# A change to a kernel

A Trainium2 kernel in raw Bass. Each change is traced through the code before it is run; then its result is given, and at the end why.

## The inputs

From the reference program:

~~~python
kernel_name = 'mk_macaron_d1_jaxref_r8_edc369'
_drawn_inputs = setup_inputs
def setup_inputs(seed: int=0):
    np.random.seed(seed)
    _w = jnp.asarray
    def _L0_attn_setup():
        import jax, jax.numpy as jnp
        import numpy as np
        D_MODEL = 128
        NUM_HEADS = 16
        B, S = (1, 512)
        key = jax.random.key(seed)
        kx, kq, kk, kv, ko = jax.random.split(key, 5)
        std = (1.0 / D_MODEL) ** 0.5
        def trunc(k):
            return std * jax.random.truncated_normal(k, -3.0, 3.0, (D_MODEL, D_MODEL), dtype=jnp.float32)
        return {'x': jax.random.normal(kx, (B, S, D_MODEL), dtype=jnp.float32), 'W_Q': trunc(kq), 'W_K': trunc(kk), 'W_V': trunc(kv), 'W_O': trunc(ko)}
    _L0_attn_in = _L0_attn_setup()
    def _L0_ffn_setup():
        import jax, jax.numpy as jnp
        import numpy as np
        NUM_EXPERTS = 8
        TOP_K = 2
        def _swiglu(x, w1, w2, w3):
            return jax.nn.silu(x @ w1) * (x @ w3) @ w2
        key = jax.random.key(seed)
        ks = jax.random.split(key, 9)
        B, S, D, H, E = (1, 128, 128, 128, NUM_EXPERTS)
        std = 0.02
        return {'x': jax.random.normal(ks[0], (B, S, D), jnp.float32), 'router_w': jax.random.normal(ks[1], (D, E), jnp.float32) * std, 'expert_bias': jnp.zeros((E,), jnp.float32), 'w1': jax.random.normal(ks[2], (E, D, H), jnp.float32) * std, 'w2': jax.random.normal(ks[3], (E, H, D), jnp.float32) * std, 'w3': jax.random.normal(ks[4], (E, D, H), jnp.float32) * std, 'sw1': jax.random.normal(ks[5], (D, H), jnp.float32) * std, 'sw2': jax.random.normal(ks[6], (H, D), jnp.float32) * std, 'sw3': jax.random.normal(ks[7], (D, H), jnp.float32) * std}
    _L0_ffn_in = _L0_ffn_setup()
    _d = {'L0_attn_x': _L0_attn_in['x'], 'L0_attn_W_Q': _L0_attn_in['W_Q'], 'L0_attn_W_K': _L0_attn_in['W_K'], 'L0_attn_W_V': _L0_attn_in['W_V'], 'L0_attn_W_O': _L0_attn_in['W_O'], 'L0_ffn_router_w': _L0_ffn_in['router_w'], 'L0_ffn_expert_bias': _L0_ffn_in['expert_bias'], 'L0_ffn_w1': _L0_ffn_in['w1'], 'L0_ffn_w2': _L0_ffn_in['w2'], 'L0_ffn_w3': _L0_ffn_in['w3'], 'L0_ffn_sw1': _L0_ffn_in['sw1'], 'L0_ffn_sw2': _L0_ffn_in['sw2'], 'L0_ffn_sw3': _L0_ffn_in['sw3']}
    _x0 = _d['L0_attn_x']
    _d['L0_attn_x'] = jax.random.normal(jax.random.fold_in(jax.random.key(seed), 1), (32, 256, 128), dtype=_x0.dtype)
    del _x0
    return _d
def setup_inputs(seed=0):
    import zlib
    import numpy as np
    out = dict(_drawn_inputs(seed))
    spreads = {'L0_ffn_expert_bias': (0.0, 0.8)}
    factors = {'L0_ffn_router_w': 8.0,
     'L0_ffn_w1': 8.0,
     'L0_ffn_w2': 8.0,
     'L0_ffn_w3': 8.0,
     'L0_ffn_sw1': 8.0,
     'L0_ffn_sw2': 8.0,
     'L0_ffn_sw3': 8.0}
    for name, (base, spread) in spreads.items():
        noise = np.random.default_rng([zlib.crc32(name.encode()), seed]).standard_normal(out[name].shape)
        drawn = base * np.exp(spread * noise) if base else spread * noise
        out[name] = jnp.asarray(drawn.astype(out[name].dtype))
    for name, factor in factors.items():
        out[name] = (out[name] * factor).astype(out[name].dtype)
    return out
~~~

## The kernel

This version passes the check below. Parts that the changes do not touch are left out, as marked.

~~~python
from contextlib import ExitStack
import concourse.bass as bass
from concourse import mybir
ALU = mybir.AluOpType
ACT = mybir.ActivationFunctionType
AX = mybir.AxisListType
F32 = mybir.dt.float32
F16 = mybir.dt.float16
BF16 = mybir.dt.bfloat16
P = 128
SEQ = 256
TILES = 4
CHUNK = TILES * P
CHUNKS = 32 * SEQ // CHUNK
EXPERTS = 8
STEPS = EXPERTS + 1
LAG = 3
LN_EPS = 1e-5
HEADS = 16
HEAD = P // HEADS
GROUPS = 4
ROWS = P // GROUPS
MAX_ROW = 3 * HEAD
# ... lines 24 to 49 stand in the diff
    if not isinstance(value, int) or value > 0:
        eng.wait_ge(sem, value)
LN_STEPS = 2 * TILES
def chunk_rows(x, c):
    first = (c - CHUNKS if isinstance(c, int) and c >= CHUNKS else c) * TILES
    return lambda t: x[:, first + t, :]
def norm_stats(dve, nc, c, rows, buf, step, scaled):
    base = c * LN_STEPS
    wait_count(dve, scaled, c)
    for t in range(TILES):
        nc.vector.bn_stats(buf["stats"][:, t, :], rows(t)).then_inc(step, 1)
    dve.wait_ge(step, base + TILES)
    nc.vector.memset(buf["spare"][:, :], 0.0)
    for t in range(TILES):
        nc.vector.bn_aggr(buf["moments"][:, t, :], buf["stats"][:, t, :]).then_inc(step, 1)
def norm_root(pool, nc, c, buf, step, rooted):
    pool.wait_ge(step, (c + 1) * LN_STEPS)
    nc.gpsimd.tensor_tensor(buf["var_eps"][:, :], buf["moments"][:, :, 1], buf["eps"][:, :], ALU.add).then_inc(rooted, 1)
# ... lines 68 to 72 left out
        last = nc.vector.tensor_scalar(buf["xn"][:, t, :], rows(t), buf["moments"][:, t, 0:1],
                                       buf["rstd"][:, t:t + 1], ALU.subtract, ALU.mult)
    last.then_inc(scaled, 1)
WEIGHTS = ("w1", "w3", "w2", "router", "attn")
class WeightPreparation:
    def __init__(self, nc, ctx, consts, w, ffn, attn, bias, router):
        def sb(name, shape, dt):
            return ctx.enter_context(nc.sbuf_tensor(name, shape, dt))
        def sem(name):
            return ctx.enter_context(nc.semaphore(name))
        self.nc, self.consts, self.w = nc, consts, w
        self.ffn, self.attn, self.bias, self.router = ffn, attn, bias, router
        self.raw = {n: sb(f"raw_{n}", [P, STEPS, P], F32) for n in ("w1", "w3", "w2")}
        self.raw["router"] = sb("raw_router", [P, EXPERTS], F32)
# ... lines 87 to 92 left out
        self.pool_tables, self.dve_tables, self.attn_turned = sem("pool_tables"), sem("dve_tables"), sem("attn_turned")
# ... lines 94 to 98 left out
    def load(self, sp):
        for n in ("w1", "w3", "w2"):
            shared, routed = self.ffn[n]
            sp.dma_start(self.raw[n][:, 0, :], shared).then_inc(self.loaded[n], DMA)
            sp.dma_start(self.raw[n][:, 1:STEPS, :], routed.rearrange("e d h -> d e h")).then_inc(self.loaded[n], DMA)
            if n == "w1":
                sp.dma_start(self.raw["router"][:, :], self.router).then_inc(self.loaded["router"], DMA)
                sp.dma_start(self.consts["bias"][:, :],
                             self.bias.rearrange("(a e) -> a e", a=1).to_broadcast([P, EXPERTS])
                             ).then_inc(self.bias_loaded, DMA)
        for i, n in enumerate(self.attn):
            sp.dma_start(self.raw["attn"][:, i, :], self.attn[n]).then_inc(self.loaded["attn"], DMA)
    def loads(self, name):
        return {"router": 1, "attn": len(self.attn)}.get(name, 2) * DMA
    def pool_consts(self, pool):
        nc, consts = self.nc, self.consts
# ... lines 115 to 118 left out
        nc.gpsimd.affine_select(out=consts["causal"][:, :], in_=self.zeros[:, :], compare_op=ALU.is_ge, fill=-FAR,
                                base=0, pattern=[[-1, P]], channel_multiplier=1).then_inc(self.pool_tables, 1)
        nc.gpsimd.memset(consts["eps"][:, :], LN_EPS).then_inc(self.pool_tables, 1)
        nc.gpsimd.memset(consts["power"][:, :], -0.5).then_inc(self.pool_tables, 1)
        for e in range(EXPERTS):
            nc.gpsimd.memset(consts["order"][:, e:e + 1], float(EXPERTS - e)).then_inc(self.pool_tables, 1)
    def wait_pool_tables(self, eng):
        eng.wait_ge(self.pool_tables, 3 + EXPERTS)
    def dve_consts(self, dve):
        nc, consts = self.nc, self.consts
        dve.wait_ge(self.ident_done, 1)
# ... lines 130 to 142 stand in the diff
            last = self.nc.tensor.transpose(bank[:, i * P:(i + 1) * P], self.raw["attn"][:, i, :],
                                            self.consts["ident"][:, :])
        last.then_inc(self.attn_turned, 1)
    def high(self, act, name, bank=None):
        if name == "attn":
            act.wait_ge(self.attn_turned, 1)
            src = bank[:, :].rearrange("p (i n) -> p i n", n=P)
        else:
            act.wait_ge(self.loaded[name], self.loads(name))
            src = self.view(name)
        self.nc.scalar.activation(self.part(name, "hi"), src, ACT.Copy).then_inc(self.hi_done[name], 1)
    def low(self, eng, engine, name, bank=None):
        eng.wait_ge(self.hi_done[name], 1)
        src = bank[:, :].rearrange("p (i n) -> p i n", n=P) if name == "attn" else self.view(name)
        engine.tensor_tensor(self.part(name, "lo"), src, self.part(name, "hi"),
# ... lines 158 to 164 stand in the diff
        def bank(name):
# ... lines 166 to 243 stand in the diff
                    elif step == 2:
                        dve.wait_ge(expd_done, c + 1)
                    else:
                        dve.wait_ge(gate_step, c * GATE_STEPS + step)
# ... lines 248 to 426 stand in the diff
                    for i, (hs, ws) in enumerate(pairs):
                        last = nc.tensor.matmul(y[:, tile], hs[k][:, tile], ws[:, e, :],
                                                start=(e == 0 and t == 0 and i == 0),
# ... lines 430 to 515 stand in the diff
                n, k = c * STEPS + e, e % 3
# ... lines 517 to 526 stand in the diff
                prepare.wait_pool_tables(pool)
            if not made:
                norm_root(pool, nc, 0, buf, ln_step, ln_rooted)
            if prepare:
# ... lines 531 to 537 stand in the diff
    for name, low_place in (("sel_q", 2), ("sel_k", 1)):
        table = consts[name][:, :, :].rearrange("p g (j r) -> p g j r", r=ROWS)
        for place in range(ROWS // HEAD):
            for first in (0, half):
                dst = table[:, first:first + half, :, place * HEAD:(place + 1) * HEAD]
                if place == MAX_ROW // HEAD:
                    nc.vector.tensor_scalar(dst, ident[:, first:first + half, :, :], 0.0, None,
                                            ALU.mult).then_inc(done, 1)
                else:
                    src = half - first if place == low_place else first
                    nc.vector.tensor_copy(dst, ident[:, src:src + half, :, :]).then_inc(done, 1)
    nc.vector.tensor_reduce(consts["max_row"][:, :], consts["ident"][:, MAX_ROW:P:ROWS], AX.X,
                            ALU.add).then_inc(done, 1)
# ... lines 551 to 555 left out
SHIFT = {n: -2 if n == "x" else -1 if n in ("m00", "m01") or n[0] in "qkQKv" else 1 if n in ("o10", "o11", "y1", "z1")
# ... lines 557 to 561 left out
def job_at(c, name):
    if isinstance(c, int):
        turn = c + SHIFT[name]
# ... lines 565 to 568 left out
def attention_phase(nc, x, consts, w, norms):
    with ExitStack() as ctx:
        def sb(name, shape, dt):
            return ctx.enter_context(nc.sbuf_tensor(f"{name}_at", shape, dt))
        def bank(name):
            return ctx.enter_context(nc.psum_tensor(f"{name}_at", [P, CHUNK], F32))
        def sem(name):
            return ctx.enter_context(nc.semaphore(f"{name}_at"))
        ident, ident16 = consts["ident"], consts["ident16"]
        buf, xn = norms, norms["xn"]
        ln_step, ln_rooted, ln_done = norms["step"], norms["rooted"], norms["done"]
        norm0 = CHUNKS
        xt_hi, xt_lo = norms["xt_hi"][0], norms["xt_lo"][0]
# ... lines 582 to 599 left out
        xhi_done, qkhi_done, yhi_done, inv_done = (sem(n) for n in ("xhi_done", "qkhi_done", "yhi_done", "inv_done"))
# ... lines 601 to 612 left out
        def unit_ahead(c, slot, b, j):
            at = b * UNITS + j + UNITS + 1
            later, at = divmod(at, 2 * UNITS)
# ... lines 616 to 802 left out
            def norm(c):
                if isinstance(c, int) and c >= CHUNKS:
                    wait_taken(dve, c - CHUNKS, "z1")
                norm_stats(dve, nc, norm0 + c, chunk_rows(x, c), buf, ln_step, ln_done)
# ... lines 807 to 885 left out
        def _(act):
            def job(c, slot, name):
# ... lines 888 to 896 left out
                src, done = take(act, c, name)
# ... lines 898 to 927 left out
            def turn(c, slot):
# ... lines 929 to 947 left out
        def _(pool):
# ... lines 949 to 957 left out
            def turn(c, slot):
# ... lines 959 to 963 left out
            run_chunks(turn)
def macaron_kernel(nc, L0_attn_x, L0_attn_W_Q, L0_attn_W_K, L0_attn_W_V, L0_attn_W_O, L0_ffn_router_w,
                   L0_ffn_expert_bias, L0_ffn_w1, L0_ffn_w2, L0_ffn_w3, L0_ffn_sw1, L0_ffn_sw2, L0_ffn_sw3, out):
    with ExitStack() as ctx:
        def sb(name, shape, dt):
            return ctx.enter_context(nc.sbuf_tensor(name, shape, dt))
        x = sb("x", [P, CHUNKS * TILES, P], F32)
        consts = {
            "ident": sb("ident", [P, P], F32), "ident16": sb("ident16", [P, P], F16),
            "ident_b": sb("ident_b", [P, P], BF16), "causal": sb("causal", [P, P], BF16),
# ... lines 974 to 980 stand in the diff
        w = {f"{n}_{part}": sb(f"{n}_{part}", [P, STEPS, P], F16)
             for n in ("w1", "w3", "w2") for part in ("hi", "lo")}
        for part in ("hi", "lo"):
            w["router_" + part] = sb("router_" + part, [P, EXPERTS], F16)
            w["attn_" + part] = sb("attn_" + part, [P, 4, P], F16)
        ffn = {"w1": (L0_ffn_sw1, L0_ffn_w1), "w3": (L0_ffn_sw3, L0_ffn_w3), "w2": (L0_ffn_sw2, L0_ffn_w2)}
        attn = {"wq": L0_attn_W_Q, "wk": L0_attn_W_K, "wv": L0_attn_W_V, "wo": L0_attn_W_O}
        x_dram = L0_attn_x.rearrange("b s d -> (b s) d")
        out_dram = out.rearrange("b s d -> (b s) d")
        norms = {
            "stats": sb("stats", [P, TILES, 6], F32), "moments": sb("moments", [P, TILES, 2], F32),
# ... lines 992 to 1007 stand in the diff
def kernel(**inputs):
    import numpy as _np
    import concourse.bacc as _bacc
    from concourse import mybir as _mybir
    from concourse.bass_utils import run_bass_kernel_spmd as _run
    nc = _bacc.Bacc("TRN2", target_bir_lowering=False, num_devices=1)
    arrays, args = {}, []
    for name in _INS:
        a = _np.ascontiguousarray(inputs[name])
        arrays[f"in_{name}_dram"] = a
        args.append(nc.dram_tensor(f"in_{name}_dram", a.shape, _mybir.dt.from_np(a.dtype), kind="ExternalInput").ap())
# ... lines 1019 to 1025 left out
~~~

## The check

Each version is built for the chip and then run in the instruction-level simulator with its race detector on. The run must end, and the outputs must be finite and agree with the reference within bounds. A version can fail by a data race, a semaphore race, a deadlock, NaN or inf, wrong values, a read of memory that it has not written, or a refusal by the build. The simulator fills memory that was never written with NaN and refuses most reads of bytes that still belong to an earlier tile.

## Change 1, to the kernel above

~~~diff
--- before.py
+++ after.py
@@ -24,26 +24,17 @@
 SCALE = float(HEAD) ** -0.5
 UNITS = 4
 FAR = 1e30
-GATE_PLACES = (0, 0, 0, 0, 0, 0, 0, 2, 2, 4, 5, 7, 7, 9, 10, 12, 13, 15, 16)
-GATE_STEPS = 21
+GATE_STEPS = 19
+GATE_PLACES = (2, 2, 2, 4, 6, 8, 10, 12, 14, 16) + (GATE_STEPS,) * (2 * STEPS - 9)
+GATE_PLACES_FIRST = (0, 0) + (GATE_STEPS,) * (2 * STEPS - 1)
+GATES_BEGIN = (7, 1)
+X_AHEAD = 6
 DMA = 16
-def run_pairs(eng, chunk):
-    chunk(0, 0)
-    chunk(1, 1)
-    with eng.Fori(1, CHUNKS // 2 - 1) as pair:
-        chunk(pair * 2, 0)
-        chunk(pair * 2 + 1, 1)
-    chunk(CHUNKS - 2, 0)
-    chunk(CHUNKS - 1, 1)
 def run_chunks(chunk):
     for c in range(CHUNKS):
         chunk(c, c % 2)
 def is_first(c):
     return isinstance(c, int) and c == 0
-def is_second(c):
-    return isinstance(c, int) and c == 1
-def is_last(c):
-    return isinstance(c, int) and c == CHUNKS - 1
 def exists(c):
     return not isinstance(c, int) or 0 <= c < CHUNKS
 def wait_count(eng, sem, value):
@@ -130,13 +121,8 @@
         ident = consts["ident"]
         nc.vector.tensor_copy(consts["ident16"][:, :], ident[:, :]).then_inc(self.dve_tables, 1)
         nc.vector.tensor_copy(consts["ident_b"][:, :], ident[:, :]).then_inc(self.dve_tables, 1)
-        K = 2 * EXPERTS
-        nc.vector.tensor_tensor(consts["select_gate"][:, :, :],
-                                ident[0:K, 0:EXPERTS].unsqueeze(2).to_broadcast([K, EXPERTS, P]),
-                                ident[0:K, EXPERTS:K].unsqueeze(2).to_broadcast([K, EXPERTS, P]),
-                                ALU.add).then_inc(self.dve_tables, 1)
     def wait_dve_tables(self, eng):
-        eng.wait_ge(self.dve_tables, 3)
+        eng.wait_ge(self.dve_tables, 2)
     def turn_attn(self, pe, bank):
         pe.wait_ge(self.loaded["attn"], self.loads("attn"))
         for i in range(len(self.attn)):
@@ -158,7 +144,7 @@
                              ALU.subtract).then_inc(self.lo_done[name], 1)
     def wait_split(self, eng, name):
         eng.wait_ge(self.lo_done[name], 1)
-def ffn_phase(nc, x, consts, w, norms, phase, x_dram, out, prepare=None):
+def ffn_phase(nc, x, consts, w, norms, phase, x_dram, out, gates_dram, prepare=None):
     with ExitStack() as ctx:
         def sb(name, shape, dt):
             return ctx.enter_context(nc.sbuf_tensor(f"{name}_{phase}", shape, dt))
@@ -166,78 +152,100 @@
             return ctx.enter_context(nc.psum_tensor(f"{name}_{phase}", [P, CHUNK], F32))
         def sem(name):
             return ctx.enter_context(nc.semaphore(f"{name}_{phase}"))
-        ident, select_gate = consts["ident"], consts["select_gate"]
+        ident = consts["ident"]
         buf, xn = norms, norms["xn"]
         ln_step, ln_rooted, ln_done = norms["step"], norms["rooted"], norms["done"]
-        xt_hi, xt_lo = norms["xt_hi"], norms["xt_lo"]
         norm0 = 2 * CHUNKS * phase
         made = 1 if phase > 0 else 0
         more = 1 if out is None else 0
-        silu = [sb(f"silu{s}", [P, CHUNK], F32) for s in range(2)]
-        prod = sb("prod", [P, CHUNK], F32)
+        def turned(c):
+            return (c + 2 * (1 - made)) % 3
+        xt_hi, xt_lo = norms["xt_hi"], norms["xt_lo"]
+        silu_shared = sb("silu_shared", [P, CHUNK], F32)
+        prod = [sb(f"prod{s}", [P, CHUNK], F32) for s in range(2)]
         h = [sb(f"h{s}", [P, CHUNK], F32) for s in range(3)]
         h_hi = [sb(f"h_hi{s}", [P, CHUNK], F16) for s in range(3)]
         h_lo = [sb(f"h_lo{s}", [P, CHUNK], F16) for s in range(3)]
-        gate_t = [sb(f"gate_t{s}", [2 * EXPERTS, CHUNK], F16) for s in range(2)]
-        g = {n: sb(n, [P, TILES, EXPERTS], F32) for n in
-             ("shifted", "expd", "score", "biased", "hit", "rank", "first", "rest", "second", "gate")}
+        gate_wide = [sb(f"gate_wide{s}", [P, EXPERTS, CHUNK], F32) for s in range(2)]
+        gate_rows = sb("gate_rows", [EXPERTS * TILES, P], F32)
+        g = {n: sb(n, [P, TILES, EXPERTS], F32) for n in ("shifted", "first", "chosen")}
+        gate = sb("gate", [P, EXPERTS, TILES], F32)
         top = {n: sb(n, [P, TILES], F32) for n in ("peak", "total", "inverse", "best1", "who1", "best2", "who2")}
-        gate_parts = sb("gate_parts", [P, TILES, 2 * EXPERTS], F16)
         a_bank = [bank(f"a{s}") for s in range(2)]
         b_bank = [bank(f"b{s}") for s in range(2)]
-        gate_bank, r_bank = bank("gate_b"), bank("r_b")
+        turn_bank, r_bank = bank("turn"), bank("r_b")
         y_bank = [bank(f"y_b{s}") for s in range(2)]
-        logits = r_bank[:, 0:TILES * EXPERTS].rearrange("p (t e) -> p t e", e=EXPERTS)
-        gate_tp = r_bank[0:2 * EXPERTS, 256:512].bitcast(F16)
+        for i, n in enumerate(("logits", "expd", "score", "biased", "hit", "rank", "rest", "second")):
+            g[n] = r_bank[:, i * TILES * EXPERTS:(i + 1) * TILES * EXPERTS].rearrange("p (t e) -> p t e", e=EXPERTS)
+        logits = g["logits"]
+        gate_tp = r_bank[0:EXPERTS * TILES, 256:256 + P]
         x_loaded = [sem(f"x_loaded{s}") for s in range(2)]
+        gate_loaded = [sem(f"gate_loaded{e}") for e in range(EXPERTS)]
         xt_done, xhi_done, xlo_done = (sem(n) for n in ("xt_done", "xhi_done", "xlo_done"))
-        logits_done, gate_step, expd_done, gate_tp_done, gate_t_done = (
-            sem(n) for n in ("logits_done", "gate_step", "expd_done", "gate_tp_done", "gate_t_done"))
-        a_done, b_done, silu_done, prod_done, gate_b_done, h_done = (
-            sem(n) for n in ("a_done", "b_done", "silu_done", "prod_done", "gate_b_done", "h_done"))
+        logits_done, gate_step, expd_done, gate_tp_done, rows_done, rows_stored = (
+            sem(n) for n in ("logits_done", "gate_step", "expd_done", "gate_tp_done", "rows_done", "rows_stored"))
+        a_done, b_done, silu_done, prod_done, h_done = (
+            sem(n) for n in ("a_done", "b_done", "silu_done", "prod_done", "h_done"))
         hhi_done, hlo_done, w2_done, x_added, stored = (
             sem(n) for n in ("hhi_done", "hlo_done", "w2_done", "x_added", "stored"))
-        def turned_x(c, slot):
-            return y_bank[0 if is_first(c) else 1 - slot][:, :]
         block = ctx.enter_context(nc.Block())
         @block.sync
         def _(sp):
+            def load_x(c):
+                src = x_dram.rearrange("(c p) d -> p c d", p=P)
+                wait_count(sp, x_loaded[c % 2], c // 2 * DMA)
+                sp.dma_start(x[:, c * TILES:(c + 1) * TILES, :],
+                             src[:, c * TILES:(c + 1) * TILES, :]).then_inc(x_loaded[c % 2], DMA)
+            def spread_gates(c):
+                sp.wait_ge(rows_done, c + 1)
+                wait_count(sp, prod_done, (c - 1) * EXPERTS)
+                sp.dma_start(gates_dram[c % 2], gate_rows[:, :]).then_inc(rows_stored, DMA)
+                sp.wait_ge(rows_stored, (c + 1) * DMA)
+                for e in range(EXPERTS):
+                    wait_count(sp, gate_loaded[e], c * DMA)
+                    row = gates_dram[c % 2][e * TILES:(e + 1) * TILES, :].rearrange("(a t) n -> a (t n)", a=1)
+                    sp.dma_start(gate_wide[c % 2][:, e, :], row.to_broadcast([P, CHUNK])).then_inc(gate_loaded[e], DMA)
+            def store(c):
+                dst = out.rearrange("(c p) d -> p c d", p=P)
+                sp.wait_ge(x_added, c + 1)
+                sp.dma_start(dst[:, c * TILES:(c + 1) * TILES, :],
+                             x[:, c * TILES:(c + 1) * TILES, :]).then_inc(stored, DMA)
             if x_dram is not None:
-                src = x_dram.rearrange("(c p) d -> p c d", p=P)
-                for c in range(CHUNKS):
-                    if c == 1:
-                        prepare.load(sp)
-                    wait_count(sp, x_loaded[c % 2], c // 2 * DMA)
-                    sp.dma_start(x[:, c * TILES:(c + 1) * TILES, :],
-                                 src[:, c * TILES:(c + 1) * TILES, :]).then_inc(x_loaded[c % 2], DMA)
+                load_x(0)
+                prepare.load(sp)
+                for c in range(1, X_AHEAD):
+                    load_x(c)
+            for c in range(CHUNKS):
+                spread_gates(c)
+                if x_dram is not None and c + X_AHEAD < CHUNKS:
+                    load_x(c + X_AHEAD)
+                if out is not None and c > 1:
+                    store(c - 2)
             if out is not None:
-                dst = out.rearrange("(c p) d -> p c d", p=P)
-                with sp.Fori(0, CHUNKS) as c:
-                    sp.wait_ge(x_added, c + 1)
-                    sp.dma_start(dst[:, bass.ds(c * TILES, TILES), :],
-                                 x[:, bass.ds(c * TILES, TILES), :]).then_inc(stored, DMA)
+                store(CHUNKS - 2)
+                store(CHUNKS - 1)
                 sp.wait_ge(stored, CHUNKS * DMA)
         @block.vector
         def _(dve):
-            def norm(c, slot):
-                if isinstance(c, int) and c >= CHUNKS:
+            def norm(c):
+                if c >= CHUNKS:
                     dve.wait_ge(x_added, c - CHUNKS + 1)
                 elif x_dram is not None:
-                    dve.wait_ge(x_loaded[slot], ((c - slot) // 2 + 1) * DMA if isinstance(c, int)
-                                else (c - slot) * (DMA // 2) + DMA)
+                    dve.wait_ge(x_loaded[c % 2], (c // 2 + 1) * DMA)
                 norm_stats(dve, nc, norm0 + c, chunk_rows(x, c), buf, ln_step, ln_done)
             def scale(c):
                 wait_count(dve, xt_done, c - made)
                 norm_scale(dve, nc, norm0 + c, chunk_rows(x, c), buf, ln_rooted, ln_done)
-            def split_x(c, slot):
+            def split_x(c):
                 dve.wait_ge(xhi_done, c + 1 - made)
-                nc.vector.tensor_tensor(xt_lo[slot][:, :], turned_x(c, slot), xt_hi[slot][:, :],
+                nc.vector.tensor_tensor(xt_lo[turned(c)][:, :], turn_bank[:, :], xt_hi[turned(c)][:, :],
                                         ALU.subtract).then_inc(xlo_done, 1)
             def gates(c, first, last):
                 def wide(v):
                     return v[:, :].unsqueeze(2).to_broadcast([P, TILES, EXPERTS])
                 bias = consts["bias"][:, :].unsqueeze(1).to_broadcast([P, TILES, EXPERTS])
                 order = consts["order"][:, :].unsqueeze(1).to_broadcast([P, TILES, EXPERTS])
+                shifted, first_hit, chosen = (g[n][:, :, :] for n in ("shifted", "first", "chosen"))
                 for step in range(first, last):
                     if step == 0:
                         dve.wait_ge(logits_done, c + 1)
@@ -248,179 +256,170 @@
                     if step == 0:
                         done = nc.vector.tensor_reduce(top["peak"][:, :], logits, AX.X, ALU.max)
                     elif step == 1:
-                        done = nc.vector.tensor_tensor(g["shifted"][:, :, :], logits, wide(top["peak"]), ALU.subtract)
+                        done = nc.vector.tensor_tensor(shifted, logits, wide(top["peak"]), ALU.subtract)
                     elif step == 2:
-                        done = nc.vector.tensor_reduce(top["total"][:, :], g["expd"][:, :, :], AX.X, ALU.add)
+                        done = nc.vector.tensor_reduce(top["total"][:, :], g["expd"], AX.X, ALU.add)
                     elif step == 3:
                         done = nc.vector.reciprocal(top["inverse"][:, :], top["total"][:, :])
                     elif step == 4:
-                        done = nc.vector.tensor_tensor(g["score"][:, :, :], g["expd"][:, :, :], wide(top["inverse"]),
+                        done = nc.vector.tensor_tensor(g["score"], g["expd"], wide(top["inverse"]), ALU.mult)
+                    elif step == 5:
+                        done = nc.vector.tensor_tensor(g["biased"], g["score"], bias, ALU.add)
+                    elif step == 6:
+                        done = nc.vector.tensor_reduce(top["best1"][:, :], g["biased"], AX.X, ALU.max)
+                    elif step == 7:
+                        done = nc.vector.tensor_tensor(g["hit"], g["biased"], wide(top["best1"]), ALU.is_equal)
+                    elif step == 8:
+                        done = nc.vector.tensor_tensor(g["rank"], g["hit"], order, ALU.mult)
+                    elif step == 9:
+                        done = nc.vector.tensor_reduce(top["who1"][:, :], g["rank"], AX.X, ALU.max)
+                    elif step == 10:
+                        done = nc.vector.tensor_tensor(first_hit, g["rank"], wide(top["who1"]), ALU.is_equal)
+                    elif step == 11:
+                        done = nc.vector.scalar_tensor_tensor(g["rest"], first_hit, -FAR, g["biased"],
+                                                              ALU.mult, ALU.add)
+                    elif step == 12:
+                        done = nc.vector.tensor_reduce(top["best2"][:, :], g["rest"], AX.X, ALU.max)
+                    elif step == 13:
+                        done = nc.vector.tensor_tensor(g["hit"], g["rest"], wide(top["best2"]), ALU.is_equal)
+                    elif step == 14:
+                        done = nc.vector.tensor_tensor(g["rank"], g["hit"], order, ALU.mult)
+                    elif step == 15:
+                        done = nc.vector.tensor_reduce(top["who2"][:, :], g["rank"], AX.X, ALU.max)
+                    elif step == 16:
+                        done = nc.vector.tensor_tensor(g["second"], g["rank"], wide(top["who2"]), ALU.is_equal)
+                    elif step == 17:
+                        done = nc.vector.tensor_tensor(chosen, g["second"], first_hit, ALU.add)
+                    else:
+                        wait_count(dve, gate_tp_done, c)
+                        done = nc.vector.tensor_tensor(gate[:, :, :].rearrange("p e t -> p t e"), g["score"], chosen,
                                                        ALU.mult)
-                    elif step == 5:
-                        done = nc.vector.tensor_tensor(g["biased"][:, :, :], g["score"][:, :, :], bias, ALU.add)
-                    elif step == 6:
-                        done = nc.vector.tensor_reduce(top["best1"][:, :], g["biased"][:, :, :], AX.X, ALU.max)
-                    elif step == 7:
-                        done = nc.vector.tensor_tensor(g["hit"][:, :, :], g["biased"][:, :, :], wide(top["best1"]),
-                                                       ALU.is_equal)
-                    elif step == 8:
-                        done = nc.vector.tensor_tensor(g["rank"][:, :, :], g["hit"][:, :, :], order, ALU.mult)
-                    elif step == 9:
-                        done = nc.vector.tensor_reduce(top["who1"][:, :], g["rank"][:, :, :], AX.X, ALU.max)
-                    elif step == 10:
-                        done = nc.vector.tensor_tensor(g["first"][:, :, :], g["rank"][:, :, :], wide(top["who1"]),
-                                                       ALU.is_equal)
-                    elif step == 11:
-                        done = nc.vector.scalar_tensor_tensor(g["rest"][:, :, :], g["first"][:, :, :], -FAR,
-                                                              g["biased"][:, :, :], ALU.mult, ALU.add)
-                    elif step == 12:
-                        done = nc.vector.tensor_reduce(top["best2"][:, :], g["rest"][:, :, :], AX.X, ALU.max)
-                    elif step == 13:
-                        done = nc.vector.tensor_tensor(g["hit"][:, :, :], g["rest"][:, :, :], wide(top["best2"]),
-                                                       ALU.is_equal)
-                    elif step == 14:
-                        done = nc.vector.tensor_tensor(g["rank"][:, :, :], g["hit"][:, :, :], order, ALU.mult)
-                    elif step == 15:
-                        done = nc.vector.tensor_reduce(top["who2"][:, :], g["rank"][:, :, :], AX.X, ALU.max)
-                    elif step == 16:
-                        done = nc.vector.tensor_tensor(g["second"][:, :, :], g["rank"][:, :, :], wide(top["who2"]),
-                                                       ALU.is_equal)
-                    elif step == 17:
-                        done = nc.vector.tensor_tensor(g["hit"][:, :, :], g["first"][:, :, :], g["second"][:, :, :],
-                                                       ALU.add)
-                    elif step == 18:
-                        done = nc.vector.tensor_tensor(g["gate"][:, :, :], g["hit"][:, :, :], g["score"][:, :, :],
-                                                       ALU.mult)
-                    elif step == 19:
-                        wait_count(dve, gate_tp_done, c)
-                        done = nc.vector.tensor_copy(gate_parts[:, :, 0:EXPERTS], g["gate"][:, :, :])
-                    else:
-                        done = nc.vector.tensor_tensor(gate_parts[:, :, EXPERTS:2 * EXPERTS], g["gate"][:, :, :],
-                                                       gate_parts[:, :, 0:EXPERTS], ALU.subtract)
                     done.then_inc(gate_step, 1)
             def beside(c, e, place):
-                first, last = GATE_PLACES[2 * e + place], GATE_PLACES[2 * e + place + 1]
-                if not is_last(c):
-                    gates(c + 1, first, last)
-            def swiglu(c, slot, e):
-                n, k = c * STEPS + e, (slot + e) % 2
+                at = GATE_PLACES_FIRST if c == 0 else GATE_PLACES
+                if c + 1 < CHUNKS:
+                    gates(c + 1, at[2 * e + place], at[2 * e + place + 1])
+                if c + 2 < CHUNKS and (e, place) == GATES_BEGIN:
+                    gates(c + 2, 0, 2)
+            def swiglu(c, e):
+                n, k = c * STEPS + e, (c + e) % 2
                 dve.wait_ge(silu_done, n + 1)
+                if e == 0:
+                    dve.wait_ge(b_done, n + 1)
+                    wait_count(dve, hhi_done, n - 2)
+                    wait_count(dve, hlo_done, n - 2)
+                    nc.vector.tensor_tensor(h[e % 3][:, :], silu_shared[:, :], b_bank[k][:, :],
+                                            ALU.mult).then_inc(h_done, 1)
+                    return
+                gated = c * EXPERTS + e - 1
+                wait_count(dve, h_done, n - 1)
+                dve.wait_ge(gate_loaded[e - 1], (c + 1) * DMA)
+                nc.vector.tensor_tensor(prod[k][:, :], a_bank[k][:, :], gate_wide[c % 2][:, e - 1, :],
+                                        ALU.mult).then_inc(prod_done, 1)
+                beside(c, e, 0)
+                dve.wait_ge(prod_done, gated + 1)
                 dve.wait_ge(b_done, n + 1)
                 wait_count(dve, hhi_done, n - 2)
                 wait_count(dve, hlo_done, n - 2)
-                if e == 0:
-                    nc.vector.tensor_tensor(h[e % 3][:, :], silu[k][:, :], b_bank[k][:, :], ALU.mult).then_inc(prod_done, 1)
-                    return
-                gated = c * EXPERTS + e - 1
-                wait_count(dve, h_done, gated)
-                nc.vector.tensor_tensor(prod[:, :], silu[k][:, :], b_bank[k][:, :], ALU.mult).then_inc(prod_done, 1)
-                beside(c, e, 0)
-                dve.wait_ge(prod_done, n + 1)
-                dve.wait_ge(gate_b_done, gated + 1)
-                nc.vector.tensor_tensor(h[e % 3][:, :], prod[:, :], gate_bank[:, :], ALU.mult).then_inc(h_done, 1)
-            def residual(c, slot):
+                nc.vector.tensor_tensor(h[e % 3][:, :], prod[k][:, :], b_bank[k][:, :], ALU.mult).then_inc(h_done, 1)
+            def residual(c):
                 dve.wait_ge(w2_done, (c + 1) * STEPS)
-                rows = x[:, bass.ds(c * TILES, TILES), :]
-                nc.vector.scalar_tensor_tensor(rows, y_bank[slot][:, :].rearrange("p (t d) -> p t d", d=P), 0.5, rows,
+                rows = x[:, c * TILES:(c + 1) * TILES, :]
+                nc.vector.scalar_tensor_tensor(rows, y_bank[c % 2][:, :].rearrange("p (t d) -> p t d", d=P), 0.5, rows,
                                                ALU.mult, ALU.add).then_inc(x_added, 1)
-            def chunk(c, slot):
+            def chunk(c):
                 for e in range(STEPS):
-                    swiglu(c, slot, e)
-                    if e == 0 and exists(c + 1 - more):
-                        split_x(c + 1, 1 - slot)
-                    if e == 1 and exists(c + 2 - 2 * more):
-                        norm(c + 2, slot)
-                    if e == 3 and exists(c + 2 - 2 * more):
+                    swiglu(c, e)
+                    if e == 0 and c + 2 < CHUNKS + 2 * more:
+                        norm(c + 2)
+                    if e == 2 and c + 2 < CHUNKS + 2 * more:
                         scale(c + 2)
-                    if e == 5 and not is_first(c):
-                        residual(c - 1, 1 - slot)
+                    if e == 3 and c > 0:
+                        residual(c - 1)
+                    if e == 4 and c + 2 < CHUNKS + more:
+                        split_x(c + 2)
                     beside(c, e, 1)
-                    if e == 0 and not is_first(c):
-                        gates(c, GATE_PLACES[-1], GATE_STEPS)
             if prepare:
                 prepare.dve_consts(dve)
             if not made:
-                norm(0, 0)
+                norm(0)
                 scale(0)
             if prepare:
                 prepare.low(dve, nc.vector, "router")
                 prepare.low(dve, nc.vector, "w1")
             if not made:
-                split_x(0, 0)
+                split_x(0)
             if prepare:
                 prepare.low(dve, nc.vector, "w3")
                 dve.wait_ge(prepare.bias_loaded, DMA)
                 prepare.wait_pool_tables(dve)
             if not made:
-                norm(1, 1)
+                norm(1)
                 scale(1)
             gates(0, 0, GATE_STEPS)
+            split_x(1)
             if prepare:
                 prepare.low(dve, nc.vector, "attn", y_bank[1])
-            run_pairs(dve, chunk)
+            for c in range(CHUNKS):
+                chunk(c)
             if prepare:
                 select_heads(nc, consts, prepare.dve_tables)
-            residual(CHUNKS - 1, 1)
+            residual(CHUNKS - 1)
         @block.tensor
         def _(pe):
-            def turn_x(c, slot):
+            def turn_x(c):
                 pe.wait_ge(ln_done, norm0 + c + 1)
-                wait_count(pe, x_added, c - 2)
-                if is_second(c):
-                    wait_count(pe, xlo_done, 1 - made)
+                wait_count(pe, xlo_done, c - made)
                 for t in range(TILES):
-                    last = nc.tensor.transpose(turned_x(c, slot)[:, t * P:(t + 1) * P], xn[:, t, :], ident[:, :])
+                    last = nc.tensor.transpose(turn_bank[:, t * P:(t + 1) * P], xn[:, t, :], ident[:, :])
                 last.then_inc(xt_done, 1)
-            def router(c, slot):
+            def router(c):
                 wait_count(pe, xhi_done, c + 1 - made)
                 wait_count(pe, xlo_done, c + 1 - made)
-                wait_count(pe, gate_t_done, c)
+                wait_count(pe, gate_step, (c - 1) * GATE_STEPS + 2 if c else 0)
                 for t in range(TILES):
                     tile = slice(t * P, (t + 1) * P)
-                    pairs = ((xt_hi, w["router_hi"]), (xt_hi, w["router_lo"]), (xt_lo, w["router_hi"]))
+                    hi, lo = xt_hi[turned(c)], xt_lo[turned(c)]
+                    pairs = ((hi, w["router_hi"]), (hi, w["router_lo"]), (lo, w["router_hi"]))
                     for i, (xs, ws) in enumerate(pairs):
-                        last = nc.tensor.matmul(logits[:, t, :], xs[slot][:, tile], ws[:, :],
-                                                start=(i == 0), stop=(i == 2))
+                        last = nc.tensor.matmul(logits[:, t, :], xs[:, tile], ws[:, :], start=(i == 0), stop=(i == 2))
                 last.then_inc(logits_done, 1)
             def turn_gates(c):
                 pe.wait_ge(gate_step, (c + 1) * GATE_STEPS)
-                for t in range(TILES):
-                    last = nc.tensor.transpose(gate_tp[:, t * P:(t + 1) * P], gate_parts[:, t, :],
-                                               consts["ident16"][:, :])
-                last.then_inc(gate_tp_done, 1)
-            def up(c, slot, e):
-                n, k = c * STEPS + e, (slot + e) % 2
+                wait_count(pe, rows_done, c)
+                nc.tensor.transpose(gate_tp, gate[:, :, :].rearrange("p e t -> p (e t)"),
+                                    ident[:, :]).then_inc(gate_tp_done, 1)
+            def wait_a_free(n):
+                c, e = divmod(n - 2, STEPS)
+                if n >= 2 and e == 0:
+                    pe.wait_ge(silu_done, n - 1)
+                elif n >= 2:
+                    pe.wait_ge(prod_done, c * EXPERTS + e)
+            def up(c, e):
+                n, k, s = c * STEPS + e, (c + e) % 2, turned(c)
                 if e == 0:
                     wait_count(pe, xhi_done, c + 1 - made)
                     wait_count(pe, xlo_done, c + 1 - made)
-                for dst, name, free, done in ((a_bank, "w1", silu_done, a_done), (b_bank, "w3", prod_done, b_done)):
-                    if prepare and is_first(c) and e == 0:
+                for dst, name, done in ((a_bank, "w1", a_done), (b_bank, "w3", b_done)):
+                    if prepare and n == 0:
                         prepare.wait_split(pe, name)
-                    wait_count(pe, free, n - 1)
+                    if name == "w1":
+                        wait_a_free(n)
+                    else:
+                        wait_count(pe, h_done, n - 1)
                     pairs = ((w[name + "_hi"], xt_hi), (w[name + "_lo"], xt_hi), (w[name + "_hi"], xt_lo))
                     for i, (ws, xs) in enumerate(pairs):
-                        last = nc.tensor.matmul(dst[k][:, :], ws[:, e, :], xs[slot][:, :], start=(i == 0), stop=(i == 2))
+                        last = nc.tensor.matmul(dst[k][:, :], ws[:, e, :], xs[s][:, :], start=(i == 0), stop=(i == 2))
                     last.then_inc(done, 1)
-                    if name == "w1" and e > 1:
-                        spread_gate(c, slot, e - 1)
-                    elif name == "w1" and e == 0 and not is_first(c):
-                        spread_gate(c - 1, 1 - slot, STEPS - 1)
-            def spread_gate(c, slot, e):
-                if e == 1:
-                    pe.wait_ge(gate_t_done, c + 1)
-                wait_count(pe, h_done, c * EXPERTS + e - 1)
-                nc.tensor.matmul(gate_bank[:, :], select_gate[:, e - 1, :], gate_t[slot][:, :],
-                                 start=True, stop=True).then_inc(gate_b_done, 1)
-            def down(c, slot, e):
-                n, k, y = c * STEPS + e, e % 3, y_bank[slot]
+            def down(c, e):
+                n, k, y = c * STEPS + e, e % 3, y_bank[c % 2]
                 pe.wait_ge(hhi_done, n + 1)
                 pe.wait_ge(hlo_done, n + 1)
-                if prepare and is_first(c) and e == 0:
+                if prepare and n == 0:
                     prepare.wait_split(pe, "attn")
                     prepare.wait_split(pe, "w2")
                 if e == 0:
                     wait_count(pe, x_added, c - 1)
-                    wait_count(pe, xlo_done, min(c + 2, CHUNKS + more) - made if isinstance(c, int) else c + 2 - made)
                 pairs = ((h_hi, w["w2_hi"]), (h_hi, w["w2_lo"]), (h_lo, w["w2_hi"]))
                 for t in range(TILES):
                     tile = slice(t * P, (t + 1) * P)
@@ -430,86 +429,94 @@
                                                 stop=(e == STEPS - 1 and t == TILES - 1 and i == 2),
                                                 skip_group_check=True)
                 last.then_inc(w2_done, 1)
-            def chunk(c, slot):
+            def chunk(c):
                 for e in range(STEPS):
-                    up(c, slot, e)
-                    if e == 0 and exists(c + 1 - more):
-                        turn_x(c + 1, 1 - slot)
+                    up(c, e)
+                    if c == 0 and e == 1:
+                        turn_gates(0)
+                        router(1)
+                    if e == 4 and c + 2 < CHUNKS + more:
+                        turn_x(c + 2)
+                    if e == 6 and c + 2 < CHUNKS:
+                        router(c + 2)
+                    if e == (2 if c == 0 else 6) and c + 1 < CHUNKS:
+                        turn_gates(c + 1)
                     if e >= LAG:
-                        down(c, slot, e - LAG)
-                    elif not is_first(c):
-                        down(c - 1, 1 - slot, STEPS - LAG + e)
-                    if e == 1:
-                        turn_gates(c)
-                    if e == 2 and not is_last(c):
-                        router(c + 1, 1 - slot)
+                        down(c, e - LAG)
+                    elif c > 0:
+                        down(c - 1, STEPS - LAG + e)
             if prepare:
                 pe.wait_ge(prepare.ident_done, 1)
             if not made:
-                turn_x(0, 0)
+                turn_x(0)
             if prepare:
                 prepare.wait_split(pe, "router")
-            router(0, 0)
+            router(0)
+            turn_x(1)
             if prepare:
                 prepare.turn_attn(pe, y_bank[1])
                 prepare.wait_dve_tables(pe)
-            run_pairs(pe, chunk)
-            spread_gate(CHUNKS - 1, 1, STEPS - 1)
+            for c in range(CHUNKS):
+                chunk(c)
             for e in range(STEPS - LAG, STEPS):
-                down(CHUNKS - 1, 1, e)
+                down(CHUNKS - 1, e)
         @block.scalar
         def _(act):
-            def split_x(c, slot):
+            def split_x(c):
                 act.wait_ge(xt_done, c + 1 - made)
-                wait_count(act, b_done, (c - 1) * STEPS)
-                nc.scalar.activation(xt_hi[slot][:, :], turned_x(c, slot), ACT.Copy).then_inc(xhi_done, 1)
+                wait_count(act, b_done, (c - 2) * STEPS)
+                nc.scalar.activation(xt_hi[turned(c)][:, :], turn_bank[:, :], ACT.Copy).then_inc(xhi_done, 1)
             def expd(c):
                 act.wait_ge(gate_step, c * GATE_STEPS + 2)
-                nc.scalar.activation(g["expd"][:, :, :], g["shifted"][:, :, :], ACT.Exp).then_inc(expd_done, 1)
-            def take_gates(c, slot):
+                nc.scalar.activation(g["expd"], g["shifted"][:, :, :], ACT.Exp).then_inc(expd_done, 1)
+            def take_gates(c):
                 act.wait_ge(gate_tp_done, c + 1)
-                wait_count(act, gate_b_done, (c - 1) * EXPERTS)
-                nc.scalar.activation(gate_t[slot][:, :], gate_tp, ACT.Copy).then_inc(gate_t_done, 1)
-            def silu_a(c, slot, e):
-                n, k = c * STEPS + e, (slot + e) % 2
+                wait_count(act, rows_stored, c * DMA)
+                nc.scalar.activation(gate_rows[:, :], gate_tp, ACT.Copy).then_inc(rows_done, 1)
+            def silu_a(c, e):
+                n, k = c * STEPS + e, (c + e) % 2
                 act.wait_ge(a_done, n + 1)
-                wait_count(act, prod_done, n - 1)
-                nc.scalar.activation(silu[k][:, :], a_bank[k][:, :], ACT.Silu).then_inc(silu_done, 1)
-            def split_h(c, slot, e):
+                if e == 0:
+                    wait_count(act, h_done, n - STEPS + 1)
+                dst = silu_shared if e == 0 else a_bank[k]
+                nc.scalar.activation(dst[:, :], a_bank[k][:, :], ACT.Silu).then_inc(silu_done, 1)
+            def split_h(c, e):
                 n, k = c * STEPS + e, e % 3
-                if e == 0:
-                    act.wait_ge(prod_done, n + 1)
-                else:
-                    act.wait_ge(h_done, c * EXPERTS + e)
+                act.wait_ge(h_done, n + 1)
                 wait_count(act, w2_done, n - 2)
                 wait_count(act, hlo_done, n - 2)
                 nc.scalar.activation(h_hi[k][:, :], h[k][:, :], ACT.Copy).then_inc(hhi_done, 1)
-            def chunk(c, slot):
+            def chunk(c):
                 for e in range(STEPS):
-                    silu_a(c, slot, e)
-                    if e == 0 and exists(c + 1 - more):
-                        split_x(c + 1, 1 - slot)
-                    if e == 1:
-                        take_gates(c, slot)
+                    silu_a(c, e)
+                    if c == 0 and e == 1:
+                        take_gates(0)
+                        expd(1)
+                    if c > 0 and e == 0 and c + 1 < CHUNKS:
+                        expd(c + 1)
+                    if e == 4 and c + 2 < CHUNKS + more:
+                        split_x(c + 2)
+                    if e == (2 if c == 0 else 6) and c + 1 < CHUNKS:
+                        take_gates(c + 1)
                     if e > 0:
-                        split_h(c, slot, e - 1)
-                    elif not is_first(c):
-                        split_h(c - 1, 1 - slot, STEPS - 1)
-                    if e == 3 and not is_last(c):
-                        expd(c + 1)
+                        split_h(c, e - 1)
+                    elif c > 0:
+                        split_h(c - 1, STEPS - 1)
             if prepare:
                 prepare.high(act, "router")
                 prepare.high(act, "w1")
             if not made:
-                split_x(0, 0)
+                split_x(0)
             if prepare:
                 prepare.high(act, "w3")
                 prepare.high(act, "w2")
             expd(0)
+            split_x(1)
             if prepare:
                 prepare.high(act, "attn", y_bank[1])
-            run_pairs(act, chunk)
-            split_h(CHUNKS - 1, 1, STEPS - 1)
+            for c in range(CHUNKS):
+                chunk(c)
+            split_h(CHUNKS - 1, STEPS - 1)
         @block.gpsimd
         def _(pool):
             def low_part(c, e):
@@ -517,10 +524,10 @@
                 pool.wait_ge(hhi_done, n + 1)
                 wait_count(pool, w2_done, n - 2)
                 nc.gpsimd.tensor_tensor(h_lo[k][:, :], h[k][:, :], h_hi[k][:, :], ALU.subtract).then_inc(hlo_done, 1)
-            def chunk(c, slot):
+            def chunk(c):
                 for e in range(STEPS):
                     low_part(c, e)
-                    if e == 1 and exists(c + 2 - 2 * more):
+                    if e == 0 and c + 2 < CHUNKS + 2 * more:
                         norm_root(pool, nc, norm0 + c + 2, buf, ln_step, ln_rooted)
             if prepare:
                 prepare.pool_consts(pool)
@@ -531,7 +538,8 @@
                 prepare.low(pool, nc.gpsimd, "w2")
             if not made:
                 norm_root(pool, nc, 1, buf, ln_step, ln_rooted)
-            run_pairs(pool, chunk)
+            for c in range(CHUNKS):
+                chunk(c)
 def select_heads(nc, consts, done):
     ident = consts["ident"][:, :].rearrange("p (g j d) -> p g j d", g=GROUPS, j=UNITS)
     half = GROUPS // 2
@@ -974,7 +982,6 @@
             "bias": sb("bias", [P, EXPERTS], F32), "order": sb("order", [P, EXPERTS], F32),
             "power": sb("power", [P, TILES], F32), "eps": sb("eps", [P, TILES], F32),
             "max_row": sb("max_row", [P, 1], F32),
-            "select_gate": sb("select_gate", [2 * EXPERTS, EXPERTS, P], F16),
         }
         for n in ("sel_q", "sel_k"):
             consts[n] = sb(n, [P, GROUPS, P], F16)
@@ -992,16 +999,17 @@
             "rstd": sb("rstd", [P, TILES], F32), "var_eps": sb("var_eps", [P, TILES], F32),
             "power": consts["power"], "eps": consts["eps"], "spare": sb("spare", [P, 1], F32),
             "xn": sb("xn", [P, TILES, P], F32),
-            "xt_hi": [sb(f"xt_hi{s}", [P, CHUNK], F16) for s in range(2)],
-            "xt_lo": [sb(f"xt_lo{s}", [P, CHUNK], F16) for s in range(2)],
+            "xt_hi": [sb(f"xt_hi{s}", [P, CHUNK], F16) for s in range(3)],
+            "xt_lo": [sb(f"xt_lo{s}", [P, CHUNK], F16) for s in range(3)],
         }
         for n in ("step", "rooted", "done"):
             norms[n] = ctx.enter_context(nc.semaphore(f"ln_{n}"))
+        gates_dram = [nc.dram_tensor(f"gate_rows{s}", (EXPERTS * TILES, P), F32, kind="Internal").ap() for s in range(2)]
         with ExitStack() as first:
             prepare = WeightPreparation(nc, first, consts, w, ffn, attn, L0_ffn_expert_bias, L0_ffn_router_w)
-            ffn_phase(nc, x, consts, w, norms, 0, x_dram, None, prepare)
+            ffn_phase(nc, x, consts, w, norms, 0, x_dram, None, gates_dram, prepare)
         attention_phase(nc, x, consts, w, norms)
-        ffn_phase(nc, x, consts, w, norms, 1, None, out_dram)
+        ffn_phase(nc, x, consts, w, norms, 1, None, out_dram, gates_dram)
 _INS = ['L0_attn_x', 'L0_attn_W_Q', 'L0_attn_W_K', 'L0_attn_W_V', 'L0_attn_W_O', 'L0_ffn_router_w',
         'L0_ffn_expert_bias', 'L0_ffn_w1', 'L0_ffn_w2', 'L0_ffn_w3', 'L0_ffn_sw1', 'L0_ffn_sw2', 'L0_ffn_sw3']
 _OUTS = [((32, 256, 128), 'float32')]
~~~

### Trace

1. The hunks, in order.
   - Constants and helpers: `GATE_STEPS = 19`, new place tables, `GATES_BEGIN`, `X_AHEAD`. `run_pairs`, `is_second` and `is_last` go.
   - `select_gate` goes, and the table wait drops to 2.
   - Buffers: three `xt` slots, `silu_shared`, two `prod`, `gate_wide`, `gate_rows`, `turn_bank`. Seven gate temporaries move beside `logits` in `r_bank`.
   - SP: gates go through DRAM and come back broadcast. Loads and stores are interleaved with them.
   - DVE: 19 gate steps, gating before the `b_bank` product, and `h_done` counting every step.
   - PE: `turn_x` two chunks ahead, new `router` wait, fp32 `turn_gates`, `wait_a_free`; `spread_gate` goes.
   - ACT: in-place silu, `take_gates` into `gate_rows`, moved `expd`. Pool: `norm_root` at e=0.
   - Top level: third slots and `gates_dram`.

2. Space. PSUM holds a×2, b×2, turn, r, y×2 = 8 banks of 2 KiB. In `r_bank`, eight tables of 32 columns fill 0..255 and `gate_tp` is 256..383. SBUF grows by about 32 KiB, nearly all `gate_wide`. The large printed tensors are `x` 32 KiB, `w` near 16, raw near 16, `h` parts 12, `xt` 6: with `gate_wide` and the rest roughly 120 KiB, far below 208.

3. Operand legality. The Trainium skill's PSUM page allows one PSUM tensor input per VectorE instruction. Step 1 reads `logits` and SBUF `peak`; step 4 `expd` and `inverse`; step 11 `first` (SBUF) and `biased`; step 17 `second` and `first_hit` (SBUF); step 18 `score` and `chosen` (SBUF). The product reads `a_bank` with SBUF `gate_wide`, then `prod` with `b_bank`. All have one, and PSUM writes are fp32.

4. xt slots. Phase 0 `turned(c) = (c+2)%3`: 0→2, 1→0, 16→0, which is the slot attention takes. Phase 1 has `turned(0)=0`. ACT overwrites for c=3 after `b_done` ≥ 9, chunk 0's last read; for c=16 after ≥ 126, chunk 13's last. `turn_x(c)` waits `xlo_done` ≥ c-made, so `turn_bank` has one user at a time. The slots close.

5. Do the a/b/h counts agree? For n=2, `wait_a_free` gives c=0, e=0 and waits silu 1. For n=11 it gives (1,0), silu 10. For n=12 it gives (1,1), `prod_done` ≥ 9 = 8+1. `b_bank` waits `h_done` ≥ n-1, which covers n-2. `prod[k]` waits the same count. `silu_shared` at n=9 waits `h_done` ≥ 1. Closed by these counts.

6. DRAM trip. `gate` is [e,t], so transposed row is e*4+t and its columns are tokens; reading four rows gives t*128+n, the order of `xt`. Store precedes reads by `rows_stored` ≥ (c+1)*16. Reuse at c=2 waits `prod_done` ≥ 8, and each of those products waited on its `gate_loaded`, so both the DRAM reads and `gate_wide[0]` are finished. `gate_rows` is rewritten only after `rows_stored` ≥ c*16.

7. Does the first trip deadlock? In chunk 0, `beside(0,0,1)` runs all of `gates(1, 0, 19)`. Step 0 needs `logits_done` 2, from PE `router(1)` after `up(0,1)`, whose waits are zero for n=1. `turn_gates(0)` needs `gate_step` 19, done in the prologue. Step 2 needs `expd(1)`, reached on ACT after `silu_a(0,1)` and `take_gates(0)`, both served. Step 18 needs `gate_tp_done` 1. It advances. The prologue's `split_x(1)` needs `turn_x(1)`, which needs `scale(1)`, issued before it.

8. Middle trip c=5: steps 0,1 of gates(6) ran at chunk 4 (7,1), and `expd(6)` follows at chunk 5 e=0. Steps 2..15 fill (1,0) to (4,0), and 16..18 run at (4,1). `turn_gates(6)` at e=6 waits 7*19=133. The last trip, c=15, has no gates, since `c + 1 < CHUNKS` is false. Phase 0's `scale(17)` waits `xt_done` 17, from `turn_x(16)` at chunk 14. No cycle.

9. Who shares `r_bank` in time? The PSUM page of the Trainium skill says two engines in the same bank and quadrant collide even at disjoint columns, reads included. Chunk 0 on PE at e=1 is `turn_gates(0)` then `router(1)`. Router waits:
   - `xhi_done` 2 and `xlo_done` 2, set in the prologue before `low` of attn;
   - `gate_step` ≥ 0*19+2, long met at 19.
   ACT's `take_gates(0)` waits only `gate_tp_done` 1, then reads partitions 0..31, columns 256..383. `router(1)` writes partitions 0..127, columns 0..31 of that bank. Neither waits for the other.

10. Does another wait order that pair? The removed line `wait_count(pe, gate_t_done, c)` made router follow ACT's read of `gate_tp`. Its replacement counts DVE steps alone. `rows_done` is waited in `turn_gates(1)`, after `router(1)`. Both sides become ready at the completion of the same transpose, so twelve router matmuls and the read run close together. The pair stays open.

11. A second pair, chunk c≥1, e=6. `router(c+2)` needs `xlo_done` for c+2, signalled at DVE e=4 before `beside(c,4,1)`, plus `gate_step` (c+1)*19+2. `up(c,6)` adds `h_done` c*9+5, which is h of e=4, also before `beside(c,4,1)`. Steps 16..18, which read `rank`, write `second` and read `score` in `r_bank`, are after both signals. So PE may write the bank while DVE uses it; `turn_gates(c+1)`, which waits for all 19, comes after the router.

12. A third: in chunk 0, DVE step 0 of gates(1) waits only `logits_done` 2, while `take_gates(0)` may still be reading. In later chunks `silu_done` of e=7 follows `take_gates`, so (7,1) is ordered. By bytes alone all these pairs are disjoint: `logits` was read by steps 0 and 1, and `start=True` clears bits only, so stored gate data survives. The hazard is one of bank, not value.

13. Weighing. Slots, counts, layout and progress hold. The unordered bank pairs recur in both phases; `router(1)` against `take_gates(0)` comes first and lies close in time on ordinary schedules. The forecast is a PSUM bank conflict, with the doubt that a checker looking only at bytes would let it pass.

Verdict before the run: it fails with a data race (chance of passing: 35 in 100).

### Result

The version failed with a data race.

~~~text
PsumBankConflict: PSUM bank conflict (core 0): Activation READ(r_b_0) and the earlier PE WRITE(r_b_0) both use PSUM bank 5, partitions 0-31, and nothing orders them: the earlier instruction is PE instruction #49 and engine Activation is only synchronized with PE instructions through #37.
Prior Instruction I-2739 :  PE Matmult out=[dt.float32@r_b_0_set+24:[[512, 128], [1, 8]]] in=[dt.float16@router_hi_set:[[8, 128], [1, 8]], dt.float16@xt_lo0_set+384:[[512, 128], [1, 128]]] start_tensor_calc=False stop_tensor_calc=True tile_size=(128, 128) tile_position=(0, 0)  update:S[logits_done_0]++1
Current Instruction I-6306 : ACT Activation wait:S[gate_tp_done_0]>=1 out=[dt.float32@gate_rows_0_set:[[128, 32], [1, 128]]] in=[dt.float32@r_b_0_set+256:[[512, 32], [1, 128]], 0, 1, 0] func=ActivationFunctionType.Copy  update:S[rows_done_0]++1
~~~

## Trying a fix

Steps 9 and 10 found it: PE #49, the last matmul of `router(1)`, writes `r_b_0` columns 24 to 31, and ACT I-6306, `take_gates(0)`, reads columns 256 to 383 of bank 5. Steps 11 and 12 name its siblings. The router must follow `take_gates` of the chunk before, hence `turn_gates` too.

~~~diff
--- before.py
+++ after.py
@@ -377,5 +377,5 @@
                 wait_count(pe, xhi_done, c + 1 - made)
                 wait_count(pe, xlo_done, c + 1 - made)
-                wait_count(pe, gate_step, (c - 1) * GATE_STEPS + 2 if c else 0)
+                wait_count(pe, rows_done, c)
                 for t in range(TILES):
                     tile = slice(t * P, (t + 1) * P)
@@ -438,8 +438,8 @@
                     if e == 4 and c + 2 < CHUNKS + more:
                         turn_x(c + 2)
+                    if e == (2 if c == 0 else 6) and c + 1 < CHUNKS:
+                        turn_gates(c + 1)
                     if e == 6 and c + 2 < CHUNKS:
                         router(c + 2)
-                    if e == (2 if c == 0 else 6) and c + 1 < CHUNKS:
-                        turn_gates(c + 1)
                     if e >= LAG:
                         down(c, e - LAG)
~~~

`rows_done` at c implies `gate_tp_done` c and `gate_step` c*19, so `router(c)` follows every earlier use of `r_bank`, and DVE step 0 follows the router. The risk is a deadlock at e=6: ACT reaches `take_gates(c+1)` after `silu_a(c,6)` and `split_h(c,4)`, both served by then, and `rows_stored` (c+1)*16 is long met. In chunk 0 `router(1)` waits 1 and `router(2)` waits 2. Passing is likely, unless the new DRAM trip hides a fault. Chance of passing: 80 in 100.

The patched version passed the check.

The pass confirms that one `rows_done` wait and the swap close the reported pair and leave no deadlock; neither hunk ran alone, and the patched version was not run on a chip. The patch cures the fault. It gives up the overlap of `router(1)` with `take_gates(0)` and, from chunk 1 on, of `router(c + 2)` with DVE steps 16..18, and the PE's later matmuls queue behind that wait.

## Why change 1 failed

The rule that decides the case is in the Trainium skill's PSUM page: two engines that use one bank and quadrant need an order between them, even at disjoint columns and even when one or both only read. Before the change, `wait_count(pe, gate_t_done, c)` in `router` gave that order.

A chip would be exposed too: the skill page reports a PSUM_COLLISION error, and mostly wrong data for a colliding reader, when such accesses overlap.

The trace in hindsight. The forecast was right, and by the right cause. Steps 9 and 10 decided it and hold. The result settles the doubt in step 13: the checker reports bank conflicts at disjoint columns.

The pairs of steps 11 and 12 follow from the same code, but the message names neither. The patched version orders both: `router(c)` waits `rows_done` c, which implies all gate steps and the `take_gates` before it, and DVE step 0 waits for the router. Neither pair was run alone.

To carry over. When a change replaces a wait that guards a PSUM bank or moves temporaries into a bank already in use, list every engine that touches that bank and quadrant, and check that semaphores order each pair of accesses from different engines, directly or through a chain, whatever the columns.
